# A change to a kernel

A Trainium2 kernel in raw Bass. Each change is traced through the code before it is run; then its result is given, and at the end why.

## The inputs

The reference program's inputs, by name, type and shape:

~~~text
x: float32 [16, 64, 256]
ctx_2048: float32 [16, 64, 256]
mask_BxS2_bk0: bool [16, 64]
L0_xattn_W_q: float32 [64, 64]
L0_xattn_W_k: float32 [64, 64]
L0_xattn_W_v: float32 [64, 64]
L0_xattn_W_o: float32 [64, 64]
L0_ffn_w_gating: float32 [2, 256, 1024]
L0_ffn_w_linear: float32 [1024, 256]
L1_xattn_Wq: float32 [256, 256]
L1_xattn_bq: float32 [256]
L1_xattn_Wkv: float32 [256, 512]
L1_xattn_bkv: float32 [512]
L1_xattn_Wp: float32 [256, 256]
L1_xattn_bp: float32 [256]
L1_ffn_w_gate: float32 [1024, 256]
L1_ffn_w_up: float32 [1024, 256]
L1_ffn_w_down: float32 [256, 1024]
L2_ffn_gate_W_packed: int32 [2048, 128]
L2_ffn_gate_scales: float32 [2048, 8]
L2_ffn_up_W_packed: int32 [2048, 128]
L2_ffn_up_scales: float32 [2048, 8]
L2_ffn_down_W_packed: int32 [256, 1024]
L2_ffn_down_scales: float32 [256, 64]
L3_xattn_gamma: float32 []
L3_ffn_gate_w: float32 [256, 16]
L3_ffn_expert_bias: float32 [16]
L3_ffn_shared_gate_w: float32 [256, 128]
L3_ffn_shared_up_w: float32 [256, 128]
L3_ffn_shared_down_w: float32 [128, 256]
L3_ffn_experts_gate_up: float32 [16, 256, 256]
L3_ffn_experts_down: float32 [16, 128, 256]
~~~

## The kernel

This version passes the check below. Parts that the changes do not touch are left out, as marked.

~~~python
from contextlib import ExitStack
import concourse.bass as bass
from concourse import mybir
F32 = mybir.dt.float32
BF16 = mybir.dt.bfloat16
FP8 = mybir.dt.float8e4
E3M4 = mybir.dt.float8e3
I16 = mybir.dt.int16
I32 = mybir.dt.int32
U8 = mybir.dt.uint8
ALU = mybir.AluOpType
ACT = mybir.ActivationFunctionType
X = mybir.AxisListType.X
P = 128
B, S, D = 16, 64, 256
T = B * S
NT = T // P
HALVES = 2
HT = NT // HALVES
# ... lines 20 to 45 left out
class Norm:
    def __init__(self, nc, ctx, sems, tag):
# ... lines 48 to 58 left out
        self.s_xn = sems(f"{tag}_ln_xn")
    def vector(self, nc, dve, x):
# ... lines 61 to 68 left out
        for j in range(HT):
            nc.vector.tensor_scalar(self.xn[:, j, :], x[:, j, :], self.moments[:, j, 0:1],
                                    self.rstd[:, j:j + 1], ALU.subtract, ALU.mult).then_inc(self.s_xn, 1)
# ... lines 72 to 75 left out
def transpose_norm(nc, pe, norm, ident, banks, s_done):
    for j in range(HT):
        pe.wait_ge(norm.s_xn, j + 1)
# ... lines 79 to 99 left out
def prologue_constants_and_context(nc, d, m, bank):
    sems = Sems(nc)
    with ExitStack() as ctx:
        def sb(name, shape, dt=F32):
            return ctx.enter_context(nc.sbuf_tensor(name, shape, dt))
        ctx_all = sb("ctx_all", [P, NT, D])
        ctxT = sb("ctxT", [P, KD, T])
        c_parts = sb("c_parts", [P, NT, NC3, D], BF16)
        w0_raw = sb("w0_raw", [P, 5, P])
        wkv = sb("wkv", [P, KD, 2 * D])
        bk = sb("bk", [P, D])
        bv = sb("bv", [P, KD])
        k_f = sb("k_f", [P, NT, D])
        k_max = sb("k_max", [P, NT, H1])
        k_scale = sb("k_scale", [P, NT, H1])
        k_inv = sb("k_inv", [P, NT, H1])
        k_parts = sb("k_parts", [P, NT, H1, QROWS], BF16)
        v_f = sb("v_f", [P, KD, T])
        v_max = sb("v_max", [P, KD])
# ... lines 119 to 125 stand in the diff
        s_ctxT_sb = sems("p_ctxT_sbuf")
        s_w0T = sems("p_w0T_psum")
        s_w0T_sb = sems("p_w0T_sbuf")
        s_k = sems("p_k_psum")
        s_kb = sems("p_k_biased")
# ... lines 131 to 149 left out
        with nc.Block() as block:
            @block.sync
            def _(sp):
                sp.dma_start(m.ident[:, :], d["identity"]).then_inc(s_load["const"], 16)
                sp.dma_start(m.had[:, :], d["hadamard"]).then_inc(s_load["const"], 16)
                sp.dma_start(ctx_all[:, :, :],
                             d["ctx_2048"].rearrange("(j b) s n -> (b s) j n", b=2)).then_inc(s_load["ctx"], 16)
                for k in range(KD):
                    sp.dma_start(wkv[:, k, :], d["L1_xattn_Wkv"][k * P:(k + 1) * P, :]).then_inc(s_load["wkv"], 16)
# ... lines 159 to 161 left out
                sp.dma_start(m.w1q[:, :, :], d["L1_xattn_Wq"].rearrange("(k p) n -> p k n", p=P)).then_inc(s_load["w1"], 16)
                sp.dma_start(m.w1p[:, :, :], d["L1_xattn_Wp"].rearrange("(k p) n -> p k n", p=P)).then_inc(s_load["w1"], 16)
                for g, name in enumerate(("L1_ffn_w_gate", "L1_ffn_w_up")):
                    sp.dma_start(m.ffn1_raw[:, g, :].rearrange("p (t n) -> p t n", n=D),
# ... lines 166 to 171 stand in the diff
                             c_parts[:, :, :, :].rearrange("p j c n -> p j (c n)")).then_inc(s_store, 16)
# ... lines 173 to 205 stand in the diff
                        act.wait_ge(s_v, n + 1)
                        nc.scalar.activation(v_f[:, c, half * HTOK:(half + 1) * HTOK], bank[4 + n][:, :], ACT.Identity,
                                             bias=bv[:, c:c + 1]).then_inc(s_vb, 1)
                for t in range(NT):
                    act.wait_ge(s_kT, t + 1)
                    nc.scalar.copy(m.kT[:, :, t * P:(t + 1) * P],
# ... lines 212 to 217 left out
                                         accum_out=m.w1_abs[:, g:g + 1]).then_inc(s_abs, 1)
                for c in range(2):
# ... lines 220 to 227 stand in the diff
                nc.gpsimd.memset(k_parts[:, :, :, 3 * N1:QROWS], 0.0).then_inc(s_small, 1)
                nc.gpsimd.memset(m.eps[:, :], LN_EPS).then_inc(s_small, 1)
# ... lines 230 to 233 left out
            def _(pe):
                pe.wait_ge(s_load["const"], 32)
                pe.wait_ge(s_load["ctx"], 16)
                for half in range(HALVES):
                    for j in range(HT):
                        for k in range(KD):
# ... lines 240 to 249 stand in the diff
                    for k in range(KD):
                        mm = nc.tensor.matmul(bank[t // 2][:, (t % 2) * D:(t % 2 + 1) * D], ctxT[:, k, t * P:(t + 1) * P],
# ... lines 252 to 264 stand in the diff
                    if t >= 2:
                        pe.wait_ge(s_kT_sb, t - 1)
                    for h in range(H1 // 2):
                        mm = nc.tensor.transpose(bank[6 + t % 2][:, :].bitcast(BF16)[:, h * P:(h + 1) * P],
                                                 k_parts[:, t, 2 * h:2 * h + 2, :].rearrange("p h r -> p (h r)"),
# ... lines 270 to 276 stand in the diff
                                                 v_int[:, c, t * P:(t + 1) * P], m.identb[:, :])
                    if t % 4 == 3:
                        mm.then_inc(s_vT, 1)
            @block.vector
            def _(dve):
# ... lines 282 to 286 left out
                dve.wait_ge(s_load["const"], 32)
                link(nc.vector.tensor_copy(m.identb[:, :], m.ident[:, :]))
                for half in range(HALVES):
                    dve.wait_ge(s_ctxT, half + 1)
                    nc.vector.tensor_copy(ctxT[:, 1, half * HTOK:(half + 1) * HTOK], bank[2 * half + 1][:, :]).then_inc(s_ctxT_sb, 1)
# ... lines 292 to 299 left out
                    link(nc.vector.tensor_tensor(ctx_all[:, :, :], ctx_all[:, :, :], c_parts[:, :, c, :], ALU.subtract))
                nc.vector.tensor_copy(c_parts[:, :, at[2], :], ctx_all[:, :, :]).then_inc(s_cp, 1)
# ... lines 302 to 308 stand in the diff
                                            ALU.add).then_inc(s_kb, 1)
                dve.wait_ge(s_kb, NT)
# ... lines 311 to 315 left out
                for half in range(HALVES):
                    tiles = slice(half * HT, (half + 1) * HT)
                    kt = k_f[:, tiles, :].rearrange("p t (h n) -> p (t h) n", n=N1)
                    part = [k_parts[:, tiles, :, i * N1:(i + 1) * N1].rearrange("p t h n -> p (t h) n") for i in range(3)]
                    inverse, scale = (a[:, tiles, :].rearrange("p t h -> p (t h)").unsqueeze(2).broadcast_to([P, HT * H1, N1])
# ... lines 321 to 336 left out
def prologue_ffn_weights(nc, d, m, bank):
    sems = Sems(nc)
# ... lines 339 to 342 left out
    with ExitStack() as ctx:
        def sb(name, shape, dt=F32):
            return ctx.enter_context(nc.sbuf_tensor(name, shape, dt))
        w1 = m.ffn1_raw
# ... lines 347 to 358 left out
        s_load = [sems(f"pf2_load{i}") for i in range(3)]
# ... lines 360 to 371 left out
        with nc.Block() as block:
            @block.sync
            def _(sp):
                def load(g):
                    n = D // 2 if g < 2 else F2 // 2
                    sp.dma_start(packed[:, g % 2, :].rearrange("p (t n) -> p t n", n=n),
                                 d[f"L2_ffn_{names[g]}_W_packed"].rearrange("(t p) n -> p t n", p=P)).then_inc(s_load[g], 16)
# ... lines 379 to 387 left out
            def _(dve):
# ... lines 389 to 393 left out
                for g in range(3):
                    nc.vector.tensor_scalar(w1[:, g, :], w1[:, g, :], inv[:, g:g + 1], 1.0, ALU.mult, ALU.min).then_inc(s_step, 1)
                    dve.wait_ge(s_step, 3 + 2 * g)
                    nc.vector.tensor_scalar(w1[:, g, :], w1[:, g, :], -1.0, ROUND, ALU.max, ALU.add).then_inc(s_step, 1)
                    dve.wait_ge(s_step, 4 + 2 * g)
                    nc.vector.tensor_scalar(wt[:, g, :], w1[:, g, :], ROUND, None, ALU.subtract).then_inc(s_ternary, 1)
# ... lines 400 to 449 left out
            def _(act):
                def without_upper_half(g):
                    act.wait_ge(s_load[g], 16)
# ... lines 453 to 470 left out
    sems = Sems(nc)
# ... lines 472 to 516 left out
    sems = Sems(nc)
# ... lines 518 to 525 left out
def attention0(nc, m, bank):
    sems = Sems(nc)
    R = 4
    with ExitStack() as ctx:
        def sb(name, shape, dt=F32):
            return ctx.enter_context(nc.sbuf_tensor(name, shape, dt))
        norm = Norm(nc, ctx, sems, "a0")
# ... lines 533 to 548 left out
        s_exp = sems("a0_exp")
# ... lines 550 to 557 left out
        with nc.Block() as block:
            @block.tensor
            def _(pe):
# ... lines 561 to 587 left out
                for r in range(R):
                    pe.wait_ge(s_exp, r + 1)
# ... lines 590 to 611 left out
            def _(act):
                act.wait_ge(s_kv, 1)
                for j in range(HT):
                    nc.scalar.copy(v[:, 2 * j:2 * j + 2, :], bank[4 + j][:, :]).then_inc(s_kv_sb, 1)
                for nh in range(KD):
                    act.wait_ge(s_kv, 2 + nh)
                    nc.scalar.copy(kT[:, nh, :], bank[2 + nh][:, :]).then_inc(s_kv_sb, 1)
                norm.scalar(nc, act, m.eps)
                for r in range(R):
                    act.wait_ge(s_shift, r + 1)
                    nc.scalar.activation(probs[:, r, :], probs[:, r, :], ACT.Exp, scale=N0 ** -0.5).then_inc(s_exp, 1)
                for r in range(R):
                    act.wait_ge(s_pT, r + 1)
                    nc.scalar.copy(probsT[:, r, :], bank[4 + r][:, :]).then_inc(s_pT_sb, 1)
            @block.vector
            def _(dve):
# ... lines 628 to 631 left out
                for r in range(R):
# ... lines 633 to 636 left out
                    nc.vector.tensor_tensor(probs[:, r, :].rearrange("p (g e) -> p g e", e=S), scores,
                                            top[:, r, :].unsqueeze(2).broadcast_to([P, 2 * HT, S]), ALU.subtract).then_inc(s_shift, 1)
                for r in range(R):
                    dve.wait_ge(s_exp, r + 1)
                    nc.vector.tensor_reduce(total[:, r, :], probs[:, r, :].rearrange("p (g e) -> p g e", e=S), X, ALU.add).then_inc(s_sum, 1)
# ... lines 642 to 657 left out
def ffn0(nc, m, bank):
    sems = Sems(nc)
    NF = F0 // P
    with ExitStack() as ctx:
        def sb(name, shape, dt=F32):
            return ctx.enter_context(nc.sbuf_tensor(name, shape, dt))
        norm = Norm(nc, ctx, sems, "f0")
# ... lines 665 to 678 left out
        with nc.Block() as block:
# ... lines 680 to 699 left out
            def _(act):
# ... lines 701 to 708 left out
                for i in range(2):
                    act.wait_ge(s_y, i + 1)
                    nc.scalar.copy(y[:, 2 * i:2 * i + 2, :], bank[4 + i][:, :]).then_inc(s_y_sb, 1)
# ... lines 712 to 728 left out
    sems.close()
def attention1(nc, m, bank):
# ... lines 731 to 737 stand in the diff
        norm = Norm(nc, ctx, sems, "a1")
        xT = sb("a1_xT", [P, KD, HTOK])
# ... lines 740 to 746 left out
        top = sb("a1_top", [P, NA])
        bias = sb("a1_bias", [P, NA])
        a_int = sb("a1_probs_int", [P, NA, T], I16)
        den = sb("a1_den", [P, HT, H1])
        inv = sb("a1_inv", [P, HT, H1])
        a = sb("a1_probs", [P, NA, T], BF16)
        aT = sb("a1_probsT", [P, NA, NT, P], BF16)
# ... lines 754 to 760 left out
        s_zero = sems("a1_q_zeroed")
# ... lines 762 to 767 left out
        s_exp = sems("a1_exp")
        s_a = sems("a1_probs")
        s_aT = [sems(f"a1_probsT{i}") for i in range(NA)]
        s_o = sems("a1_out")
        s_inv = sems("a1_inv")
# ... lines 773 to 778 left out
        NU = len(units)
        with nc.Block() as block:
            @block.sync
            def _(sp):
                for u in range(NU):
                    sp.wait_ge(s_a, u + 1)
                    if u >= NA:
                        sp.wait_ge(s_o, u - NA + 1)
                    sp.dma_start_transpose(aT[:, u % NA, :, :], a[:, u % NA, :]).then_inc(s_aT[u % NA], 16)
# ... lines 788 to 793 stand in the diff
                    h, j = units[u]
                    rows = slice(h % 2 * QROWS, h % 2 * QROWS + 3 * N1)
                    if u >= NS:
                        pe.wait_ge(s_exp, u - NS + 1)
# ... lines 798 to 801 left out
                def values(u):
                    h, j = units[u]
                    pe.wait_ge(s_aT[u % NA], 16 * (u // NA + 1))
                    for c in range(NT):
                        mm = nc.tensor.matmul(bank[6 + j // 2][:, j % 2 * D + h * N1:j % 2 * D + (h + 1) * N1],
                                              aT[:, u % NA, c, :], m.v1[:, c, h * N1:(h + 1) * N1],
                                              start=(c == 0), stop=(c == NT - 1))
                    mm.then_inc(s_o, 1)
                transpose_norm(nc, pe, norm, m.ident, (bank[6], bank[7]), s_xT)
# ... lines 811 to 817 left out
                pe.wait_ge(s_zero, 1)
# ... lines 819 to 845 left out
            def _(act):
                norm.scalar(nc, act, m.eps)
                act.wait_ge(s_xT, 1)
                nc.scalar.copy(xT[:, 0, :], bank[6][:, :]).then_inc(s_xT_sb, 1)
# ... lines 850 to 853 left out
                for u, (h, j) in enumerate(units):
                    act.wait_ge(s_bias, u + 1)
                    if u >= NA:
                        act.wait_ge(s_a, u - NA + 1)
                    nc.scalar.activation(a_int[:, u % NA, :], m.two_banks[u % NS][:, :], ACT.Exp, bias=bias[:, u % NA:u % NA + 1],
                                         scale=q_scale[:, j, h:h + 1], accum_out=den[:, j, h:h + 1]).then_inc(s_exp, 1)
# ... lines 860 to 862 left out
            def _(dve):
# ... lines 864 to 892 left out
                def top_of(u):
                    dve.wait_ge(s_s, u + 1)
                    nc.vector.tensor_reduce(top[:, u % NA:u % NA + 1], m.two_banks[u % NS][:, :], X, ALU.max).then_inc(s_top, 1)
                def bias_of(u):
                    h, j = units[u]
                    dve.wait_ge(s_top, u + 1)
                    if u >= NA:
# ... lines 900 to 917 stand in the diff
                for j in range(HT):
                    nc.vector.tensor_tensor(o[:, j, :].rearrange("p (h n) -> p h n", n=N1),
# ... lines 920 to 923 left out
                for j in range(HT):
                    link(nc.vector.tensor_tensor(m.x[:, j, :], m.x[:, j, :], m.bp1[:, :], ALU.add))
# ... lines 926 to 930 left out
def ffn1(nc, m, bank):
    sems = Sems(nc)
    NF = F1 // P
    with ExitStack() as ctx:
        def sb(name, shape, dt=F32):
            return ctx.enter_context(nc.sbuf_tensor(name, shape, dt))
        norm = Norm(nc, ctx, sems, "f1")
# ... lines 938 to 973 left out
        with nc.Block() as block:
# ... lines 975 to 1036 left out
            def _(act):
# ... lines 1038 to 1043 left out
                def quantised_copy(j):
                    act.wait_ge(s_hqT, j + 1)
                    nc.scalar.copy(hqT[:, :], bank[4][:, :].bitcast(BF16)).then_inc(s_hqT_sb, 1)
                silu(0)
                for j in range(HT):
# ... lines 1049 to 1051 left out
                    for c in range(2):
                        nc.scalar.copy(hT[:, 4 * c:4 * c + 4, :], bank[4 + c][:, :]).then_inc(s_hT_sb, 1)
# ... lines 1054 to 1125 left out
def attention2(nc, m, bank):
    sems = Sems(nc)
    with ExitStack() as ctx:
        def sb(name, shape, dt=F32):
            return ctx.enter_context(nc.sbuf_tensor(name, shape, dt))
        norm = Norm(nc, ctx, sems, "a2")
# ... lines 1132 to 1141 left out
        s_exp = sems("a2_exp")
# ... lines 1143 to 1147 left out
        with nc.Block() as block:
# ... lines 1149 to 1169 left out
            def _(act):
                norm.scalar(nc, act, m.eps)
                act.wait_ge(s_xT, 1)
                nc.scalar.copy(xT[:, 0, :], bank[6][:, :]).then_inc(s_xT_sb, 1)
                act.wait_ge(s_shift, 1)
                nc.scalar.activation(p[:, :, :], p[:, :, :], ACT.Exp).then_inc(s_exp, 1)
                act.wait_ge(s_pT, 1)
                nc.scalar.copy(pT[:, :, :], bank[1][:, :]).then_inc(s_pT_sb, 1)
            @block.vector
            def _(dve):
# ... lines 1180 to 1194 left out
                dve.wait_ge(s_exp, 1)
# ... lines 1196 to 1205 left out
def ffn2(nc, m, bank):
    sems = Sems(nc)
    NF = F2 // P
    with ExitStack() as ctx:
        def sb(name, shape, dt=F32):
            return ctx.enter_context(nc.sbuf_tensor(name, shape, dt))
        norm = Norm(nc, ctx, sems, "f2")
# ... lines 1213 to 1225 left out
        with nc.Block() as block:
# ... lines 1227 to 1248 left out
            def _(act):
                norm.scalar(nc, act, m.eps)
                act.wait_ge(s_xT, 1)
                nc.scalar.copy(xT[:, 0, :], bank[6][:, :]).then_inc(s_xT_sb, 1)
# ... lines 1253 to 1271 left out
def attention3(nc, m, bank, half):
    sems = Sems(nc)
    NP = HT * 2 * (H3 // 2)
    UT = NP // HT
    US = UT // 2
    KR = NC3 * N3
    NB = 3
# ... lines 1279 to 1285 stand in the diff
        if u + AHEAD < NP:
            products.append(("top", u + AHEAD))
    place = {p: n % NB for n, p in enumerate(products)}
    with ExitStack() as ctx:
        def sb(name, shape, dt=F32):
            return ctx.enter_context(nc.sbuf_tensor(name, shape, dt))
        norm = Norm(nc, ctx, sems, "a3")
        parts = sb("a3_parts", [P, HT, NC3, D], BF16)
        qop = sb("a3_qop", [P, NP, D], BF16)
        kop = sb("a3_kop", [P, NP, D], BF16)
        one_row = sb("a3_one_row", [1, D], BF16)
        values_of = sb("a3_values", [P, 2, KD, 2, S + (VC + 1) * H3])
        spread = sb("a3_spread", [P, S])
        neg = sb("a3_negtop", [P, NP, 4], BF16)
        negT = sb("a3_negtopT", [4 * UT, HT, P], BF16)
# ... lines 1301 to 1307 left out
        s_chain = sems("a3_chain")
        s_parts = sems("a3_parts")
# ... lines 1310 to 1316 stand in the diff
        s_negT_sb = sems("a3_negtopT_sbuf")
        s_neg_store = sems("a3_negtop_stored")
        s_row = [sems(f"a3_negtop_row{j}") for j in range(HT)]
        s_sT = sems("a3_exp_scores")
        s_exp = sems("a3_exp")
# ... lines 1322 to 1328 left out
        with nc.Block() as block:
            @block.gpsimd
            def _(pool):
                nc.gpsimd.memset(one_row[:, :], 1.0).then_inc(s_ones, 1)
                nc.gpsimd.tensor_copy(spread[S:VC, :].rearrange("p (h n) -> p h n", n=N3),
                                      m.ident[S:VC, S:VC].unsqueeze(2).broadcast_to([H3, H3, N3])).then_inc(s_spread, 1)
# ... lines 1335 to 1340 left out
                for j in range(HT):
                    if j >= 2:
                        pool.wait_ge(s_o, (j - 1) * UT)
# ... lines 1344 to 1349 left out
            def _(sp):
                keys = m.k_parts[bass.ds(half * HTOK, HTOK), :, :].rearrange("(u e d) c n -> e (d c) u n", e=2, d=N3)
                for e_ in range(2):
                    sp.dma_start(kop[e_ * S:e_ * S + KR, :, :], keys[e_]).then_inc(s_kop, 16)
                sp.wait_ge(s_ones, 1)
                for e_ in range(2):
                    sp.dma_start(kop[e_ * S + KR:e_ * S + KR + 1, :, :],
# ... lines 1357 to 1365 stand in the diff
                    sp.wait_ge(s_store, 16 * (i + 1))
                    for e_ in range(2):
                        sp.dma_start(qop[e_ * S:e_ * S + KR, us, :], queries[e_][:, us, :]).then_inc(s_qop[i], 16)
                rows = m.neg_top.rearrange("(u e) n -> e u n", e=2)
                for j in range(HT):
                    sp.wait_ge(s_negT_sb, j + 1)
                    sp.dma_start(m.neg_top[j * 2 * UT:(j + 1) * 2 * UT, :].rearrange("g (h n) -> (g h) n", n=P),
                                 negT[:, j, :]).then_inc(s_neg_store, 16)
                    sp.wait_ge(s_neg_store, 16 * (j + 1))
                    for e_ in range(2):
                        sp.dma_start(qop[e_ * S + KR:e_ * S + KR + 1, j * UT:(j + 1) * UT, :],
                                     rows[e_:e_ + 1, j * UT:(j + 1) * UT, :]).then_inc(s_row[j], 16)
            @block.tensor
            def _(pe):
                def free_banks(n):
                    if n >= NB:
                        kind, u = products[n - NB]
# ... lines 1383 to 1390 stand in the diff
                            mm = nc.tensor.matmul(bank[2 * (n % NB) + e_][:, qh * D:(qh + 1) * D],
                                                  qop[rows, u, qh * P:(qh + 1) * P], kop[rows, u, :], start=True, stop=True)
                    mm.then_inc(s_s, 1)
                def exp_scores(n, u):
                    free_banks(n)
                    if u % UT == 0:
                        pe.wait_ge(s_row[u // UT], 32)
                    for e_ in range(2):
                        rows = slice(e_ * S, e_ * S + KR + 1)
# ... lines 1400 to 1403 left out
                def turn_tops(j):
                    pe.wait_ge(s_top, (j + 1) * UT)
                    if j:
                        pe.wait_ge(s_negT_sb, j)
                    nc.tensor.transpose(bank[7][:, :].bitcast(BF16)[0:4 * UT, 0:P],
                                        neg[:, j * UT:(j + 1) * UT, :].rearrange("p u i -> p (u i)"), m.identb[:, :]).then_inc(s_negT, 1)
                def values(u):
                    j, s = u // UT, u // US % 2
                    pe.wait_ge(s_exp, u + 1)
# ... lines 1413 to 1430 left out
                for n, (kind, u) in enumerate(products):
# ... lines 1432 to 1438 left out
                    else:
# ... lines 1440 to 1445 left out
                        if u > UT and u % UT == 2:
                            if u == UT + 2:
                                pe.wait_ge(s_spread, 1)
                            spread_sums(u // UT - 1)
# ... lines 1450 to 1452 left out
            def _(act):
                def out_copy(j):
                    act.wait_ge(s_o, (j + 1) * UT)
                    if j:
# ... lines 1457 to 1464 stand in the diff
                for u in range(NP):
# ... lines 1466 to 1468 left out
                    nc.scalar.activation(e[:, u % NE, :, :, :].rearrange("p e c n -> p (e c n)"), m.two_banks[place["exp", u]][:, :],
                                         ACT.Exp, scale=N3 ** -0.5).then_inc(s_exp, 1)
                    if u >= UT and u % UT == 0:
                        out_copy(u // UT - 1)
                out_copy(HT - 1)
            @block.vector
            def _(dve):
# ... lines 1476 to 1480 left out
                def negT_copy(j):
                    dve.wait_ge(s_negT, j + 1)
                    nc.vector.tensor_copy(negT[:, j, :], bank[7][:, :].bitcast(BF16)[0:4 * UT, 0:P]).then_inc(s_negT_sb, 1)
                def invert(j):
# ... lines 1485 to 1487 left out
                    nc.vector.reciprocal(inv[S:VC, :, :], out[S:VC, :, :]).then_inc(s_inv, 1)
                def result(j):
# ... lines 1490 to 1492 left out
                    for s in range(2):
                        nc.vector.scalar_tensor_tensor(y[s * S:(s + 1) * S, :], bank[7][0:S, s * D:(s + 1) * D], m.gamma[0:S, 0:1],
                                                       out[0:S, s, :], ALU.mult, ALU.mult).then_inc(s_y, 1)
                    dve.wait_ge(s_y, 2 * (j + 1))
# ... lines 1497 to 1506 stand in the diff
                    nc.vector.tensor_copy(parts[:, tiles, at[2], :], xn).then_inc(s_parts, 1)
                for n, (kind, u) in enumerate(products):
                    if kind == "top":
# ... lines 1510 to 1512 left out
                        if u >= UT and (u - 1) % UT == 0:
                            negT_copy(u // UT - 1)
                    else:
                        if u + AHEAD == NP + 1:
                            negT_copy(HT - 1)
                        if u > UT and u % UT == 1:
                            invert(u // UT - 1)
                        if u > UT and u % UT == 2:
                            result(u // UT - 1)
# ... lines 1522 to 1524 left out
def ffn3(nc, d, m, bank):
    sems = Sems(nc)
    RING = 3
    NE = E3 + 1
    with ExitStack() as ctx:
        def sb(name, shape, dt=F32):
            return ctx.enter_context(nc.sbuf_tensor(name, shape, dt))
        norm = Norm(nc, ctx, sems, "f3")
# ... lines 1533 to 1544 left out
        s_load = [sems(f"f3_load{i}") for i in range(RING)]
# ... lines 1546 to 1556 left out
        with nc.Block() as block:
            @block.sync
            def _(sp):
                sp.dma_start(w_r[:, :, :], d["L3_ffn_gate_w"].rearrange("(k p) e -> p k e", p=P)).then_inc(s_wr, 16)
                for n in range(NE):
# ... lines 1562 to 1564 left out
                    if n == 0:
                        sp.dma_start(w_gu[:, slot, :, 0:F3], d["L3_ffn_shared_gate_w"].rearrange("(k p) f -> p k f", p=P)).then_inc(s_load[slot], 16)
                        sp.dma_start(w_gu[:, slot, :, F3:], d["L3_ffn_shared_up_w"].rearrange("(k p) f -> p k f", p=P)).then_inc(s_load[slot], 16)
                        sp.dma_start(w_d[:, slot, :], d["L3_ffn_shared_down_w"]).then_inc(s_load[slot], 16)
                    else:
                        sp.dma_start(w_gu[:, slot, :, :], d["L3_ffn_experts_gate_up"][n - 1].rearrange("(k p) f -> p k f", p=P)).then_inc(s_load[slot], 16)
                        sp.dma_start(w_d[:, slot, :], d["L3_ffn_experts_down"][n - 1]).then_inc(s_load[slot], 16)
            @block.tensor
            def _(pe):
                def gate_up(n):
                    slot = n % RING
                    pe.wait_ge(s_load[slot], 32 * (n // RING + 1) + (16 if slot == 0 else 0))
# ... lines 1577 to 1604 left out
            def _(act):
                norm.scalar(nc, act, m.eps)
                act.wait_ge(s_xT, 1)
                nc.scalar.copy(xT[:, 0, :], bank[6][:, :]).then_inc(s_xT_sb, 1)
# ... lines 1609 to 1673 left out
        self.ident = sb("ident", [P, P])
# ... lines 1675 to 1679 left out
        self.ctx = sb("ctx_half", [P, HT, D])
        self.ctxTh = sb("ctxT_half", [P, KD, HTOK])
        self.w0T = sb("w0T", [P, 5, P])
# ... lines 1683 to 1686 left out
        self.bq1 = sb("bq1", [P, D])
        self.bp1 = sb("bp1", [P, D])
# ... lines 1689 to 1693 left out
        self.mask_u8 = sb("mask_u8", [P, T], U8)
# ... lines 1695 to 1701 left out
        self.gamma = sb("gamma", [P, 1])
        self.route_bias = sb("route_bias", [P, E3])
# ... lines 1704 to 1708 left out
        bank = [m.two_banks[i // 2][:, (i % 2) * 512:(i % 2 + 1) * 512] for i in range(8)]
# ... lines 1710 to 1750 left out
~~~

## The check

Each version is built for the chip and then run in the instruction-level simulator with its race detector on. The run must end, and the outputs must be finite and agree with the reference within bounds. A version can fail by a data race, a semaphore race, a deadlock, NaN or inf, wrong values, a read of memory that it has not written, or a refusal by the build. The simulator fills memory that was never written with NaN and refuses most reads of bytes that still belong to an earlier tile.

## Change 1, to the kernel above

~~~diff
--- before.py
+++ after.py
@@ -119,7 +119,7 @@
         v_inv = sb("v_inv", [P, KD])
         v_int = sb("v_int", [P, KD, T], BF16)
         abs_dump = sb("w1_abs_dump", [P, KD * F1], BF16)
-        s_load = {n: sems(f"p_load_{n}") for n in ("const", "x", "ctx", "w0", "wkv", "small", "w1", "mask")}
+        s_load = {n: sems(f"p_load_{n}") for n in ("const", "x", "ctx", "w0", "wkv", "small", "later", "w1", "mask")}
         s_zero = sems("p_w0_zeroed")
         s_small = sems("p_small")
         s_ctxT = sems("p_ctxT_psum")
@@ -166,6 +166,20 @@
                                  d[name].rearrange("(t p) n -> p t n", p=P)).then_inc(s_w1f[g], 16)
                 sp.dma_start(m.ffn1_raw[:, 2, :].rearrange("p (t n) -> p t n", n=F1),
                              d["L1_ffn_w_down"].rearrange("(t p) n -> p t n", p=P)).then_inc(s_w1f[2], 16)
+                sp.wait_ge(s_zero, 1)
+                for n, name in enumerate(("L0_xattn_W_q", "L0_xattn_W_k", "L0_xattn_W_o")):
+                    for b in range(2):
+                        sp.dma_start(w0_raw[b * S:(b + 1) * S, n, b * S:(b + 1) * S], d[name]).then_inc(s_load["w0"], 16)
+                for b in range(2):
+                    for half in range(2):
+                        sp.dma_start(w0_raw[half * S:(half + 1) * S, 3 + b, b * S:(b + 1) * S],
+                                      d["L0_xattn_W_v"]).then_inc(s_load["w0"], 16)
+                sp.dma_start(m.bq1[:, :], d["L1_xattn_bq"].partition_broadcast(P)).then_inc(s_load["later"], 16)
+                sp.dma_start(m.bp1[:, :], d["L1_xattn_bp"].partition_broadcast(P)).then_inc(s_load["later"], 16)
+                sp.dma_start(m.gamma[:, :], d["L3_xattn_gamma"].partition_broadcast(P)).then_inc(s_load["later"], 16)
+                sp.dma_start(m.route_bias[:, :], d["L3_ffn_expert_bias"].partition_broadcast(P)).then_inc(s_load["later"], 16)
+                sp.dma_start(m.mask_u8[:, :], d["mask_BxS2_bk0"].rearrange("b s -> (b s)").partition_broadcast(P)
+                              ).then_inc(s_load["mask"], 16)
                 sp.wait_ge(s_cp, 1)
                 sp.wait_ge(s_again, len(repeats))
                 sp.dma_start(m.k_parts.rearrange("(j p) c n -> p j (c n)", p=P),
@@ -173,33 +187,16 @@
                 sp.wait_ge(s_store, 16)
             @block.scalar
             def _(act):
-                act.wait_ge(s_zero, 1)
-                for n, name in enumerate(("L0_xattn_W_q", "L0_xattn_W_k", "L0_xattn_W_o")):
-                    for b in range(2):
-                        act.dma_start(w0_raw[b * S:(b + 1) * S, n, b * S:(b + 1) * S], d[name]).then_inc(s_load["w0"], 16)
-                for b in range(2):
-                    for half in range(2):
-                        act.dma_start(w0_raw[half * S:(half + 1) * S, 3 + b, b * S:(b + 1) * S],
-                                      d["L0_xattn_W_v"]).then_inc(s_load["w0"], 16)
                 act.dma_start(bk[:, :], d["L1_xattn_bkv"][0:D].partition_broadcast(P)).then_inc(s_load["small"], 16)
                 act.dma_start(bv[:, :], d["L1_xattn_bkv"][D:2 * D].rearrange("(k p) -> p k", p=P),
                               allow_slow_non_contiguous=True).then_inc(s_load["small"], 16)
-                act.dma_start(m.bq1[:, :], d["L1_xattn_bq"].partition_broadcast(P)).then_inc(s_load["small"], 16)
-                act.dma_start(m.bp1[:, :], d["L1_xattn_bp"].partition_broadcast(P)).then_inc(s_load["small"], 16)
-                act.dma_start(m.gamma[:, :], d["L3_xattn_gamma"].partition_broadcast(P)).then_inc(s_load["small"], 16)
-                act.dma_start(m.route_bias[:, :], d["L3_ffn_expert_bias"].partition_broadcast(P)).then_inc(s_load["small"], 16)
-                act.dma_start(m.mask_u8[:, :], d["mask_BxS2_bk0"].rearrange("b s -> (b s)").partition_broadcast(P)
-                              ).then_inc(s_load["mask"], 16)
                 for half in range(HALVES):
                     act.wait_ge(s_ctxT, half + 1)
                     nc.scalar.copy(ctxT[:, 0, half * HTOK:(half + 1) * HTOK], bank[2 * half][:, :]).then_inc(s_ctxT_sb, 1)
-                act.wait_ge(s_w0T, 1)
-                nc.scalar.copy(m.w0T[:, 0:4, :], bank[4][:, :]).then_inc(s_w0T_sb, 1)
-                nc.scalar.copy(m.w0T[:, 4, :], bank[5][:, 0:P]).then_inc(s_w0T_sb, 1)
                 act.wait_ge(s_cp, 1)
                 for c in repeats:
                     nc.scalar.copy(c_parts[:, :, c, :], c_parts[:, :, K_PARTS.index(K_PARTS[c]), :]).then_inc(s_again, 1)
-                act.wait_ge(s_load["small"], 16 * 6)
+                act.wait_ge(s_load["small"], 32)
                 for c in range(KD):
                     for half in range(HALVES):
                         n = c * HALVES + half
@@ -220,8 +217,12 @@
                     act.wait_ge(s_vT, c + 1)
                     nc.scalar.copy(m.v1[:, 4 * c:4 * c + 4, :],
                                    bank[4 + c][:, :].bitcast(BF16).rearrange("p (t n) -> p t n", n=D)).then_inc(s_vT_sb, 1)
+                act.wait_ge(s_w0T, 1)
+                nc.scalar.copy(m.w0T[:, 0:4, :], bank[0][:, :]).then_inc(s_w0T_sb, 1)
+                nc.scalar.copy(m.w0T[:, 4, :], bank[1][:, 0:P]).then_inc(s_w0T_sb, 1)
                 act.wait_ge(s_load["w1"], 32)
                 act.wait_ge(s_load["mask"], 16)
+                act.wait_ge(s_load["later"], 16 * 4)
             @block.gpsimd
             def _(pool):
                 nc.gpsimd.memset(w0_raw[:, :, :], 0.0).then_inc(s_zero, 1)
@@ -240,10 +241,6 @@
                             mm = nc.tensor.transpose(bank[2 * half + k][:, j * P:(j + 1) * P],
                                                      ctx_all[:, half * HT + j, k * P:(k + 1) * P], m.ident[:, :])
                     mm.then_inc(s_ctxT, 1)
-                pe.wait_ge(s_load["w0"], 16 * 10)
-                for n in range(5):
-                    mm = nc.tensor.transpose(bank[4 + n // 4][:, (n % 4) * P:(n % 4 + 1) * P], w0_raw[:, n, :], m.ident[:, :])
-                mm.then_inc(s_w0T, 1)
                 pe.wait_ge(s_ctxT_sb, 4)
                 pe.wait_ge(s_load["wkv"], 32)
                 for t in range(NT):
@@ -252,13 +249,18 @@
                                               wkv[:, k, 0:D], start=(k == 0), stop=(k == KD - 1))
                     if t % 2:
                         mm.then_inc(s_k, 1)
-                pe.wait_ge(s_w0T_sb, 2)
                 for c in range(KD):
                     for half in range(HALVES):
                         for k in range(KD):
                             mm = nc.tensor.matmul(bank[4 + c * HALVES + half][:, :], wkv[:, k, D + c * P:D + (c + 1) * P],
                                                   ctxT[:, k, half * HTOK:(half + 1) * HTOK], start=(k == 0), stop=(k == KD - 1))
                         mm.then_inc(s_v, 1)
+                pe.wait_ge(s_kb, NT)
+                pe.wait_ge(s_zero, 1)
+                pe.wait_ge(s_load["w0"], 16 * 10)
+                for n in range(5):
+                    mm = nc.tensor.transpose(bank[n // 4][:, (n % 4) * P:(n % 4 + 1) * P], w0_raw[:, n, :], m.ident[:, :])
+                mm.then_inc(s_w0T, 1)
                 pe.wait_ge(s_vb, 4)
                 for t in range(NT):
                     pe.wait_ge(s_kparts, t // HT + 1)
@@ -270,7 +272,6 @@
                                                  m.identb[:, :])
                     mm.then_inc(s_kT, 1)
                 pe.wait_ge(s_vi, 1)
-                pe.wait_ge(s_w0T_sb, 2)
                 for t in range(NT):
                     for c in range(KD):
                         mm = nc.tensor.transpose(bank[4 + t // 4][:, :].bitcast(BF16)[:, (t % 4) * D + c * P:(t % 4) * D + (c + 1) * P],
@@ -302,7 +303,7 @@
                 dve.wait_ge(s_w0f[2], 16)
                 nc.vector.tensor_scalar(m.w0l[:, :, :], wl, 240.0, -240.0, ALU.min, ALU.max,
                                         saturate=False).then_inc(s_cast, 1)
-                dve.wait_ge(s_load["small"], 16 * 6)
+                dve.wait_ge(s_load["small"], 32)
                 for t in range(NT):
                     dve.wait_ge(s_k, t // 2 + 1)
                     nc.vector.tensor_tensor(k_f[:, t, :], bank[t // 2][:, (t % 2) * D:(t % 2 + 1) * D], bk[:, :],
@@ -731,7 +732,6 @@
     sems = Sems(nc)
     NS = 3
     NA = 6
-    BACK = 2
     with ExitStack() as ctx:
         def sb(name, shape, dt=F32):
             return ctx.enter_context(nc.sbuf_tensor(name, shape, dt))
@@ -788,6 +788,13 @@
             @block.gpsimd
             def _(pool):
                 nc.gpsimd.memset(q_int[:, :, :, 3 * N1:QROWS], 0.0).then_inc(s_zero, 1)
+                for u in range(NU):
+                    pool.wait_ge(s_exp, u + 1)
+                    if u >= NA:
+                        pool.wait_ge(s_aT[u % NA], 16 * (u // NA))
+                    if u >= 1:
+                        pool.wait_ge(s_a, u)
+                    nc.gpsimd.tensor_copy(a[:, u % NA, :], a_int[:, u % NA, :]).then_inc(s_a, 1)
             @block.tensor
             def _(pe):
                 def scores(u):
@@ -900,18 +907,10 @@
                         dve.wait_ge(s_exp, u - NA + 1)
                     nc.vector.tensor_scalar(bias[:, u % NA:u % NA + 1], top[:, u % NA:u % NA + 1], q_neg[:, j, h:h + 1], LN255,
                                             ALU.mult, ALU.add).then_inc(s_bias, 1)
-                def to_bf16(u):
-                    dve.wait_ge(s_exp, u + 1)
-                    if u >= NA:
-                        dve.wait_ge(s_aT[u % NA], 16 * (u // NA))
-                    nc.vector.tensor_copy(a[:, u % NA, :], a_int[:, u % NA, :]).then_inc(s_a, 1)
-                for u in range(NU + BACK):
-                    if u < NU:
-                        top_of(u)
-                    if u >= BACK:
-                        to_bf16(u - BACK)
-                    if u < NU:
-                        bias_of(u)
+                for u in range(NU):
+                    top_of(u)
+                    bias_of(u)
+                dve.wait_ge(s_exp, NU)
                 nc.vector.reciprocal(inv[:, :, :], den[:, :, :]).then_inc(s_inv, 1)
                 dve.wait_ge(s_inv, 1)
                 dve.wait_ge(s_o, NU)
@@ -1279,7 +1278,7 @@
     NE = 3
     AHEAD = UT + UT // 2
     VC = S + H3
-    PAIR = 2
+    groups = (slice(0, 1), slice(1, 2), slice(2, HT))
     products = [("top", u) for u in range(AHEAD)]
     for u in range(NP):
         products.append(("exp", u))
@@ -1310,7 +1309,7 @@
         s_again = sems("a3_parts_repeated")
         s_store = sems("a3_parts_stored")
         s_kop = sems("a3_kop")
-        s_qop = [sems(f"a3_qop{j}") for j in range(HT // PAIR)]
+        s_qop = [sems(f"a3_qop{i}") for i in range(len(groups))]
         s_s = sems("a3_top_scores")
         s_top = sems("a3_top")
         s_negT = sems("a3_negtopT_psum")
@@ -1357,9 +1356,8 @@
                                  one_row[:, :].unsqueeze(1).broadcast_to([1, NP, D])).then_inc(s_kop, 16)
                 stored = m.q_parts.rearrange("(j p) c n -> p j (c n)", p=P)
                 queries = m.q_parts.rearrange("(u e d) c n -> e (d c) u n", e=2, d=N3)
-                for i in range(HT // PAIR):
-                    tiles = slice(i * PAIR, (i + 1) * PAIR)
-                    us = slice(i * PAIR * UT, (i + 1) * PAIR * UT)
+                for i, tiles in enumerate(groups):
+                    us = slice(tiles.start * UT, tiles.stop * UT)
                     sp.wait_ge(s_parts, i + 1)
                     sp.wait_ge(s_again, len(repeats) * (i + 1))
                     sp.dma_start(stored[:, tiles, :], parts[:, tiles, :, :].rearrange("p j c n -> p j (c n)")).then_inc(s_store, 16)
@@ -1383,8 +1381,9 @@
                         pe.wait_ge(s_top if kind == "top" else s_exp, u + 1)
                 def top_scores(n, u):
                     free_banks(n)
-                    if u % (PAIR * UT) == 0:
-                        pe.wait_ge(s_qop[u // (PAIR * UT)], 32)
+                    for i, tiles in enumerate(groups):
+                        if u == tiles.start * UT:
+                            pe.wait_ge(s_qop[i], 32)
                     for e_ in range(2):
                         rows = slice(e_ * S, e_ * S + KR)
                         for qh in range(2):
@@ -1457,8 +1456,7 @@
                         act.wait_ge(s_y, 2 * j)
                     nc.scalar.copy(out[:, :, :].rearrange("p s n -> p (s n)"), bank[6][0:VC, :]).then_inc(s_out_sb, 1)
                 norm.scalar(nc, act, m.eps)
-                for i in range(HT // PAIR):
-                    tiles = slice(i * PAIR, (i + 1) * PAIR)
+                for i, tiles in enumerate(groups):
                     act.wait_ge(s_parts, i + 1)
                     for c in repeats:
                         nc.scalar.copy(parts[:, tiles, c, :], parts[:, tiles, Q_PARTS.index(Q_PARTS[c]), :]).then_inc(s_again, 1)
@@ -1497,10 +1495,9 @@
                     nc.vector.tensor_tensor(m.x[:, j, :], m.x[:, j, :], y[:, :], ALU.add).then_inc(s_x, 1)
                 norm.vector(nc, dve, m.x)
                 at = [Q_PARTS.index(i) for i in range(3)]
-                for i in range(HT // PAIR):
-                    tiles = slice(i * PAIR, (i + 1) * PAIR)
+                for i, tiles in enumerate(groups):
                     xn = norm.xn[:, tiles, :]
-                    dve.wait_ge(norm.s_xn, (i + 1) * PAIR)
+                    dve.wait_ge(norm.s_xn, tiles.stop)
                     for c in at[:2]:
                         link(nc.vector.tensor_copy(parts[:, tiles, c, :], xn))
                         link(nc.vector.tensor_tensor(xn, xn, parts[:, tiles, c, :], ALU.subtract))
~~~

### Trace

1. The hunks in order.
   - The `s_load` dict gains "later".
   - SP gains `sp.wait_ge(s_zero, 1)`, ten w0 loads, four "later" loads and the mask load.
   - ACT loses those issues, its early w0T copies and its `s_zero` wait; its "small" wait drops from 96 to 32.
   - At the end of ACT, the w0T copies read bank[0] and bank[1], and a "later" wait is added.
   - PE moves the five w0 transposes behind the v matmuls, into banks 0 and 1, with new waits on `s_kb` and `s_zero`. Two `s_w0T_sb` waits go.
   - DVE's "small" wait becomes 32.
   - attention1 drops `BACK`; the int16-to-bf16 copy moves to the Pool, and DVE's loop shrinks and waits `s_exp` for NU.
   - attention3 replaces `PAIR` by `groups` of 1, 1 and 2 tiles in `s_qop` and in the SP, PE, ACT and DVE loops.

2. Load counts. "small" now has `bk` and `bv`, 2 × 16 = 32, and both waiters ask 32. "later" has `bq1`, `bp1`, `gamma` and `route_bias`, 64, and ACT asks `16 * 4`. "w0" has 3 × 2 + 2 × 2 = 10 DMAs, 160, and PE asks 160. The mask stays at 16. Every wait asks for the full total.

3. Does some reader rely on the old 96? ACT's `activation` after it uses `bv`; DVE's add after it uses `bk`. `bq1`, `bp1`, `gamma` have printed readers only in later functions, and ACT holds its block stream until "later" reaches 64. Lines 311 to 336 of DVE are left out; nothing printed there reads these tensors.

4. w0_raw. Pool memsets the whole tile and increments `s_zero`; SP waits for it before the first w0 DMA, as ACT did. PE waits `s_zero` and all 160. Zero, load, read are therefore ordered. SP's new wait sits after its earlier loads, and Pool's memset is its first instruction with no wait before it, so SP cannot stick there.

5. Banks 0 and 1 on the new transposes. Earlier users: the ctx transposes, read by ACT and DVE and closed by `pe.wait_ge(s_ctxT_sb, 4)`; then the k products, t = 0..3 in banks 0 and 1, read by DVE as `k_f`. PE waits `s_kb` ≥ 8, one increment per t, so t = 7 has been read too. n = 0..3 fill bank[0] columns 0 to 511; n = 4 fills bank[1] columns 0 to 127. ACT copies exactly those after `s_w0T`. Later PE work in the block goes to banks 6 and 7 (kT) and 4 and 5 (vT), so no engine pair meets in banks 0 or 1.

6. Banks 4 to 7 after the removed waits. The `s_w0T_sb` waits protected bank 4 and 5 from w0 copies that now read elsewhere. The v matmuls are the first writers of 4 to 7 in this block; kT and vT writes follow `pe.wait_ge(s_vb, 4)`, all four v reads. vT into 4 and 5 additionally follows `s_vi`. The removals leave nothing open.

7. Can the prologue lock? PE's new `s_kb` wait needs DVE, which needs `s_k` (issued earlier on PE), "small" and its own earlier work. ACT reaches `v_f` after `s_cp` from DVE and `s_v`, also issued before the new wait. ACT's w0T copies come after `s_vT`; PE issues the w0 transposes before kT and vT, and nothing printed on PE waits `s_w0T_sb` any more. SP's later `s_cp` and `s_again` waits follow its loads. No cycle appears. The lines 159-161, 212-217 and 282-286 are not visible.

8. attention1 on Pool: operands. `a_int` is an SBUF I16 tile and `a` an SBUF BF16 tile. Neither is PSUM, so GpSimd may touch both. The same conversion ran on DVE; values from Exp with the LN255 bias aim at no more than about 255, which bf16 holds exactly.

9. Pool trips. u = 0: waits `s_exp` 1, copies slot 0, `s_a` = 1. u = 1: also waits `s_a` 1. u = 6: waits `s_exp` 7, `s_aT[0]` ≥ 16, `s_a` ≥ 6, writes slot 0. The transpose of unit 0 has then read `a` slot 0. The self wait means consecutive copies complete in order, so SP's `s_a` ≥ u+1 names the right copy. ACT rewrites `a_int` slot 0 at u = 6 after `s_a` ≥ 1, so Pool has read it. Last u = NU-1 behaves alike, giving `s_a` = NU. SP's next transpose on one slot's semaphore cannot be issued before Pool has passed that slot's wait, so no mixed increments.

10. Does DVE keep its orders without `to_bf16`? `top_of(6)` overwrites slot 0, read by `bias_of(0)`. `top_of(6)` waits `s_s` 7; scores(6) waited `s_exp` ≥ 4, so exp(0) and hence bias(0) are complete. `bias_of(6)` waits `s_exp` ≥ 1 before reusing the bias slot. PSUM: scores(u) waits exp(u-3), which waited bias(u-3), after its top read. `den` is complete because `dve.wait_ge(s_exp, NU)` replaces the waits that went away with the copies.

11. A ring in attention1? exp(u) needs bias(u) and s_a(u-6); the copy needs exp(u) and the transpose of u-6; that needs s_o of u-12. DVE no longer waits on transposes at all, so it has fewer edges than before. All printed edges point to older units. PE's loop in 819-845 is left out; its interleaving is not printed.

12. attention3 groups. HT = 8 // 2 = 4, so the slices are 0:1, 1:2, 2:4 and cover all tiles once. UT = NP/4, and `us` are 0:UT, UT:2UT, 2UT:4UT. `spread` shows H3·N3 = S = 64, so a tile's 128 rows are UT·2·N3 rows: one tile equals exactly UT units of `queries`. A single-tile store therefore supplies everything its load reads.

13. Counts there. DVE waits `s_xn` 1, 2, 4 and raises `s_parts` to 1, 2, 3. ACT waits `s_parts` 1, 2, 3 and raises `s_again` by `len(repeats)` each. SP waits `len(repeats) * (i + 1)`, then `s_store` 16, 32, 48. Each `s_qop[i]` gets two DMAs, 32; PE waits 32 at u = 0, UT, 2UT. Three semaphores exist, matching `len(groups)`. DVE writes tile 1 of `parts` while SP stores tile 0: disjoint bytes. Row DMAs hit partitions KR and S+KR, disjoint from the loads.

14. Ring there? DVE and ACT finish all groups before their product loops, and SP finishes them before any `s_negT_sb` wait, so `s_qop[2]` never depends on PE. Printed uses of `PAIR` and `BACK` are all replaced; unseen lines cannot be checked.

15. Weighing. No printed line yields a fault. The riskiest new access is the w0 transposes into banks 0 and 1, closed by `pe.wait_ge(s_kb, NT)`; next is Pool's rewrite of `a`, closed by its `s_aT` wait. What remains is a stray name or wait in left-out lines. The forecast is a pass.

Verdict before the run: it passes the check (chance of passing: 88 in 100).

### Result

The version passed the check.

## Why change 1 passed

A near version failed with a data race:

~~~text
RaceCondition: Single-core race (core 0)
READ(a1_den) without proper synchronization with prior op WRITE(a1_den) which is Activation instruction #168, but this READ is only synchronized with Activation instructions through #167.
Prior Instruction I-2929 : ACT Activation wait:S[a1_probs]>=56 out=[dt.int16@a1_probs_int_set+1024:[[6144, 128], [1, 1024]], dt.float32@a1_den_set+31:[[64, 128], [1, 1]]] in=[dt.float32@banks1_set:[[1024, 128], [1, 1024]], dt.float32@a1_bias_set+1:[[6, 128], [1, 1]], dt.float32@a1_qscale_set+31:[[64, 128], [1, 1]], 0] func=ActivationFunctionType.Exp  update:S[a1_exp]++1
[cut]
~~~

From that version to this one (the hunks that bear on the fault; 15 others are left out):

~~~diff
--- before.py
+++ after.py
@@ -910,4 +911,5 @@
                     top_of(u)
                     bias_of(u)
+                dve.wait_ge(s_exp, NU)
                 nc.vector.reciprocal(inv[:, :, :], den[:, :, :]).then_inc(s_inv, 1)
                 dve.wait_ge(s_inv, 1)
~~~

The place that could most easily break is the `reciprocal` of `den` in attention1. Each ACT `activation` writes one column through `accum_out=den[:, j, h:h + 1]`, and DVE must see all of them.

In the kernel before the change, DVE's own `to_bf16` waited `dve.wait_ge(s_exp, u + 1)` up to the last unit. The change moves that wait to Pool; `dve.wait_ge(s_exp, NU)` puts it back.

The near version lacks that line. The message names the pair: a read of `a1_den` and the Activation write that waits `S[a1_probs]>=56`. From `u - NA + 1` = 56 with NA = 6, that is u = 61. Its row of 64 values gives NU = 64. DVE's last `top_of(63)` waits `s_s`, and scores(63) waited `s_exp` ≥ 63 - 3 + 1 = 61, so units 0 to 60 are covered. `bias_of(63)` asks for only 58. The first uncovered unit is 61, which fits "through #167" against #168; 62 and 63 are likewise uncovered.

The rule comes from the code and the message: inside one block, with no barrier between, a cross-engine read needs a wait that reaches the last write.

On a chip. No chip run of this version is shown, and a pass in the simulator leaves that open.

The trace in hindsight. Step 10 decided it: "`den` is complete because `dve.wait_ge(s_exp, NU)` replaces the waits that went away". Step 15 ranked the bank 0 and 1 transposes and Pool's copy above it.

Step 11, "All printed edges point to older units", is false: exp(u) waits bias(u) and Pool's copy of u waits exp(u), the same unit; the chain stays acyclic there because those edges run one way.

Step 3, "`bq1`, `bp1`, `gamma` have printed readers only in later functions", is false for `bq1`, which has no printed reader. The same step's "Lines 311 to 336 of DVE are left out" is false too: lines 316 to 320 are printed, and they read none of these tensors.

Steps 3, 7, 11 and 14 leaned on left-out lines; the pass settles those doubts in the simulator. Step 8's limit of about 255 is read off `LN255`.

To carry over. When work moves from one engine to another, list the waits that go with it and check which later reads on the old engine relied on them. For a read of a whole accumulated tensor, compute the last write that the remaining waits cover.
